# A change to a kernel

A Trainium2 kernel in raw Bass. Each change is traced through the code before it is run; then its result is given, and at the end why.

## The inputs

From the reference program:

~~~python
kernel_name = 'mk_cond_seq_d4_seqx_r8_1734e7'
~~~

The reference program's inputs, by name, type and shape:

~~~text
x: float32 [64, 32, 256]
itok_B_17_1546: int32 [64]
itok_B_1_2: int32 [64]
_lenS: int32 [64]
L0_cond_Wq: float32 [256, 256]
L0_cond_Wk: float32 [256, 256]
L0_cond_Wv: float32 [256, 256]
L0_cond_Wp: float32 [256, 256]
L0_cond_bp: float32 [256]
L0_cond_cW1: float32 [256, 1024]
L0_cond_cb1: float32 [1024]
L0_cond_cW2: float32 [1024, 256]
L0_cond_cb2: float32 [256]
L0_cond_mW1: float32 [512, 1024]
L0_cond_mb1: float32 [1024]
L0_cond_mW2: float32 [1024, 256]
L0_cond_mb2: float32 [256]
L1_cond_W_down: float32 [3, 256, 128]
L1_cond_b_down: float32 [3, 128]
L1_cond_W_up: float32 [3, 128, 256]
L1_cond_b_up: float32 [3, 256]
L1_cond_gamma: float32 [3, 256]
L1_cond_beta: float32 [3, 256]
L2_cond_W_down: float32 [3, 256, 128]
L2_cond_b_down: float32 [3, 128]
L2_cond_W_up: float32 [3, 128, 256]
L2_cond_b_up: float32 [3, 256]
L2_cond_ln_w: float32 [3, 256]
L2_cond_ln_b: float32 [3, 256]
L3_cond_W_down: float32 [3, 256, 128]
L3_cond_b_down: float32 [3, 128]
L3_cond_W_up: float32 [3, 128, 256]
L3_cond_b_up: float32 [3, 256]
L3_cond_ln_w: float32 [3, 256]
L3_cond_ln_b: float32 [3, 256]
~~~

## The kernel

This version passes the check below. Parts that the changes do not touch are left out, as marked.

~~~python
from contextlib import ExitStack
import concourse.bass as bass
from concourse import mybir
F32 = mybir.dt.float32
F32R = mybir.dt.float32r
I32 = mybir.dt.int32
ALU = mybir.AluOpType
ACT = mybir.ActivationFunctionType
AX = mybir.AxisListType
P = 128
B, T, V = 64, 32, 256
H = 4 * V
KD = 128
ROLES, LAYERS = 3, 3
VB = V // P
HB = H // P
Q = P // T
GT = 4
GR = GT * P
GB = GT * Q
NG = B // GB
AHEAD = 2
GROUPS = ((0, GR), (GR, GR), (2 * GR, GR), (3 * GR, GR // 2), (3 * GR + GR // 2, GR // 2))
NM = len(GROUPS)
WIN = P // T
NW = B // WIN
MIXED = (4, 5)
MIXED_AT = MIXED[0] * WIN
MIXED_BATCHES = len(MIXED) * WIN
WAVES = {1: (0, 1, 2, 3), 2: (4, 5, 6, 7), 3: (8, 9, 10, 11), 4: (12, 13)}
LAST = (14, 15)
# ... lines 32 to 37 stand in the diff
NCHUNK = 10
STAGES = 6
EARLY = 3
AW = 2 * V + 1
def build(nc, x, codes, roles, Wq, Wk, Wv, Wp, bp, cW1, cb1, cW2, cb2, mW1, mb1, mW2, mb2, adapters, out):
    x_rows = x.rearrange("b t v -> (b t) v")
    out_rows = out.rearrange("b t v -> (b t) v")
    with ExitStack() as ctx:
        def sb(name, shape, dt=F32, scope=ctx):
            return scope.enter_context(nc.sbuf_tensor(name, shape, dt))
        def sem(name):
            return ctx.enter_context(nc.semaphore(name))
        bank = [ctx.enter_context(nc.psum_tensor(f"bank{i}", [P, GR], F32)) for i in range(8)]
        ident = sb("ident", [P, P])
# ... lines 52 to 58 stand in the diff
        CB1, MB1, BP, CB2, MB2 = 0, 8, 16, 18, 20
        packed_w = nc.dram_tensor("packed_w", (P, ROLES * LAYERS, AW), F32).ap()
        packed_rows = nc.dram_tensor("packed_rows", (ROLES, LAYERS, 2, V), F32).ap()
        xT = sb("xT", [P, VB, NG * GR])
# ... lines 63 to 74 left out
        with ExitStack() as scope:
            first_attention = Attention(0, (4, 5), scope)
            fold = sb("fold", [P, 2, VB, V], scope=scope)
# ... lines 78 to 84 left out
            own_id = sb("own_id", [P, P], scope=scope)
            role_id = sb("role_id", [B, ROLES], scope=scope)
            earlier = sb("earlier", [B, B], scope=scope)
            bias_rows = sb("bias_rows", [22, P], scope=scope)
# ... lines 89 to 92 left out
            rk = sb("rk", [B, 2, B + 1], scope=scope)
# ... lines 94 to 101 left out
            onehot = sb("onehot", [B, B], scope=scope)
# ... lines 103 to 131 left out
        cms = sb("cms", [P, VB, GR])
# ... lines 133 to 135 left out
        h_hi = sb("h_hi", [P, 2, GR], F32R)
        h_lo = sb("h_lo", [P, 2, GR], F32R)
# ... lines 138 to 142 left out
        class Last:
            def __init__(self, n, sum_bank, turn_bank):
# ... lines 145 to 158 left out
                self.xT_ready = sem(f"last_xT_ready{n}")
# ... lines 160 to 164 left out
                self.rstd_ready = sem(f"last_rstd_ready{n}")
                self.centred = sem(f"last_centred{n}")
# ... lines 167 to 172 stand in the diff
            return c_hi[:, cols] if cols.stop <= MW1 else m_hi[:, cols.start - MW1:cols.stop - MW1]
        def low(cols):
            return c_lo[:, cols] if cols.stop <= MW1 else m_lo[:, cols.start - MW1:cols.stop - MW1]
        roles_in = sem("roles_in")
        code_in = sem("code_in")
        bias_in = sem("bias_in")
# ... lines 179 to 192 left out
        sorted_ready = sem("sorted_ready")
# ... lines 194 to 196 left out
        roles_known = sem("roles_known")
        bias_turned = sem("bias_turned")
        bias_ready = sem("bias_ready")
# ... lines 200 to 206 left out
        folded = sem("folded")
        fold_ready = sem("fold_ready")
# ... lines 209 to 214 stand in the diff
        y_ready = sem("y_ready")
        scores_done = sem("scores_done")
# ... lines 217 to 219 left out
        pd_clear = sem("pd_clear")
# ... lines 221 to 223 left out
        at_done = sem("at_done")
        at_hi_ready = sem("at_hi_ready")
        at_lo_ready = sem("at_lo_ready")
# ... lines 227 to 231 left out
        cms_copied = sem("cms_copied")
        cms_hi_ready = sem("cms_hi_ready")
        cms_lo_ready = sem("cms_lo_ready")
# ... lines 235 to 242 stand in the diff
        def mm3(pe, o, w_hi_ap, w_lo_ap, r_hi_ap, r_lo_ap, first, last):
            pe.matmul(o, w_hi_ap, r_hi_ap, start=first, stop=False)
# ... lines 245 to 253 left out
        def quarter(q):
            return slice(q * T, (q + 1) * T)
        def two(ap):
            return ap.rearrange("p (k m) -> p k m", k=2)
        PRIMED = 1
        SOFTMAX_STEPS = 4
        core = [("H", 0), ("H", 1)]
# ... lines 261 to 265 left out
        core += [("D", 2 * HB - 2), ("D", 2 * HB - 1), ("F", 0)]
        ATTENTION = {0: {("H", 10): ("X", 2), ("H", 11): ("Y", 2), ("H", 13): ("S", 2), ("H", 14): ("P", 2),
                         ("H", 15): ("Z", 2)},
# ... lines 269 to 280 stand in the diff
            return [(w, at // 4) for w, at in turns(wave, spot) if at % 4 == 1 and 0 <= at // 4 < LAYERS]
        def downs(wave, spot):
            return [(w, at // 4) for w, at in turns(wave, spot) if at % 4 == 0 and 0 <= at // 4 < LAYERS]
        def norms(wave, spot):
            return [(w, at // 4) for w, at in turns(wave, spot) if at % 4 == 2 and 0 <= at // 4 < LAYERS]
        def starts(wave, spot):
            return [w for w, at in turns(wave, spot) if at == 0]
# ... lines 288 to 294 stand in the diff
        for wave in WAVES:
            for spot in range(SPOTS):
                for kind, w, layer in ([("U", *u) for u in ups(wave, spot)] + [("D", *d) for d in downs(wave, spot)] +
                                       [("S", w, 0) for w in starts(wave, spot)] +
                                       [("T", *t) for t in turned(wave, spot)]):
# ... lines 300 to 318 left out
        def w_is_in(engine, w, layer):
            if w in MIXED:
                engine.wait_ge(mixed_in[MIXED.index(w)], 16 * WIN * (layer + 1))
            else:
# ... lines 323 to 332 stand in the diff
            sp.dma_start(roles_i[:, 0:B], roles.partition_broadcast(B)).then_inc(roles_in, 16)
            for n, w in enumerate((Wq, Wk, Wv, Wp)):
                sp.dma_start(raw[:, n, :, :], w.rearrange("(k p) m -> p k m", p=P)).then_inc(raw_in[n], 16)
            for at, n, b in ((CB1, 8, cb1), (MB1, 8, mb1), (BP, 2, bp), (CB2, 2, cb2), (MB2, 2, mb2)):
                sp.dma_start(bias_rows[at:at + n, :], b.rearrange("(j p) -> j p", p=P)).then_inc(bias_in, 16)
            n = 0
            for w, k in ((cW1, 1), (cW2, 4), (mW1, 1), (mW2, 4)):
# ... lines 340 to 347 stand in the diff
                        .then_inc(stage_in[n % STAGES], 16)
                    n += 1
            assert n == NCHUNK
            for layer, (wd, bd, wu, bu, gamma, beta) in enumerate(adapters):
                sp.dma_start(acol_rows[3 * layer:3 * layer + 3, :], bd).then_inc(adapter_in, 16)
                if layer > 0:
                    at = 9 + 6 * (layer - 1)
                    sp.dma_start(acol_rows[at:at + 6, :], bu.rearrange("r (k p) -> (r k) p", p=P)).then_inc(adapter_in, 16)
# ... lines 356 to 368 left out
            sp.dma_start(packed_rows[:, LAYERS - 1, 1, :], adapters[-1][5]).then_inc(rows_packed, 16)
            sp.wait_ge(brow_summed, 1)
# ... lines 371 to 373 left out
            sp.wait_ge(down_bias_ready, 2)
            for layer in range(LAYERS):
                sp.dma_start(w4[:, :, layer, 2 * V:AW],
# ... lines 377 to 383 stand in the diff
            sp.wait_ge(rows_packed, 16 * 2 * LAYERS)
            sp.wait_ge(weights_packed, 16 * 4 * LAYERS)
# ... lines 386 to 394 left out
            def load_up_bias(o, which, n, counter):
                sp.dma_start(o, adapters[0][3][bass.ds(which, 1), :].to_broadcast([n, V])).then_inc(counter, 16)
            roles_of = {}
            def window_weights(w, layer):
                slot, k = slot_of(w), item(w, layer)
                if layer == 0:
                    roles_of[w] = ([role(MIXED[0] + WIN * MIXED.index(w) + q) for q in range(WIN)] if w in MIXED
# ... lines 402 to 408 stand in the diff
                    for q in range(WIN):
                        load_w(batch_w(w, layer, q), roles_of[w][q], layer, mixed_in[MIXED.index(w)])
                else:
                    if k >= 2:
                        sp.wait_ge(slot.x_ready, k if w - SLOTS in MIXED and layer == 0 else k - 1)
# ... lines 414 to 435 left out
            def last_rows():
                for n, w in enumerate(LAST):
                    sp.dma_start(last[n].rows[:, :, :, :].rearrange("p l n v -> p (l n v)"),
                                 packed_rows.rearrange("r l n v -> r (l n v)")[bass.ds(roles_of[w][0], 1), :]
                                 .to_broadcast([P, LAYERS * 2 * V])).then_inc(last[n].loaded, 16)
# ... lines 441 to 446 left out
            last_weights()
# ... lines 448 to 453 stand in the diff
                      allow_small_or_imprecise_dtypes=True).then_inc(id_consts, 1)
            pool.iota(own_id[:, :], [[0, P]], base=0, channel_multiplier=1,
# ... lines 456 to 458 left out
            pool.memset(ident[:, :], 0.0).then_inc(consts_zero, 1)
# ... lines 460 to 473 left out
            def gather(g):
# ... lines 475 to 481 stand in the diff
                                        bounds_check=B * T - 1, oob_is_err=False).then_inc(counter, 16)
# ... lines 483 to 508 left out
            for layer in range(LAYERS):
                for tail in last:
# ... lines 511 to 523 stand in the diff
            act.dma_start(roles_i[:, B:B + 1], roles.rearrange("(b a) -> b a", a=1)).then_inc(roles_in, 16)
            act.dma_start(code_col_i[:, :], codes.rearrange("(b a) -> b a", a=1)).then_inc(code_in, 16)
            def turned_weights(n):
                act.wait_ge(wT_turned, n + 1)
# ... lines 528 to 547 stand in the diff
                    act.wait_ge(shifted_ready, g + 1)
                    act.activation(a.expd[:, :, :], a.shifted[:, :, :], ACT.Exp, scale=float(V) ** -0.5)\
                        .then_inc(exp_ready, 1)
                if stage_name == "Z":
                    act.wait_ge(z_done, g + 1)
# ... lines 553 to 560 stand in the diff
                rows = slice(0, GROUPS[g][1])
                if step in ("H", "Hb"):
                    b = (CB1 if n < HB else MB1) + n % HB
                    act.wait_ge(hidden_done, 2 * HB * g + n + 1)
                    act.wait_ge(h_lo_ready, PRIMED + 2 * HB * g + max(n - 1, 0))
                    act.activation(h_full[:, n % 2, rows], bank[n % 2][:, rows], ACT.Gelu, bias=bias[:, b:b + 1])\
                        .then_inc(gelu_done, 1)
                    act.wait_ge(gelu_done, PRIMED + 2 * HB * g + n + 1)
                    act.wait_ge(h_used, PRIMED + 2 * HB * g + max(n - 1, 0))
                    act.activation(h_hi[:, n % 2, rows], h_full[:, n % 2, rows], ACT.Copy).then_inc(h_hi_ready, 1)
                if step == "C":
                    for vb in range(VB):
                        act.wait_ge(cms_copied, VB * g + vb + 1)
                        act.activation(cms_hi[:, vb, rows], cms[:, vb, rows], ACT.Copy).then_inc(cms_hi_ready, 1)
            def after(wave, spot):
                for w, layer in downs(wave, spot):
# ... lines 577 to 581 left out
                    if w in MIXED:
                        for q in range(WIN):
                            ins = act.activation(window_h[:, n % 2, quarter(q)], bank[b][:, quarter(q)], ACT.Gelu,
                                                 bias=batch_w(w, layer, q)[:, 2 * V:AW])
                    else:
                        ins = act.activation(window_h[:, n % 2, :], bank[b][:, 0:P], ACT.Gelu,
                                             bias=window_w(w, layer)[:, 2 * V:AW])
# ... lines 589 to 597 left out
            def last_part(stage_name, tail, layer):
                if stage_name == "turn":
                    act.wait_ge(tail.turned, layer + 1)
                    act.activation(tail.xT[:, :, :], two(tail.turn_bank[:, 0:V]), ACT.Copy).then_inc(tail.xT_ready, 1)
                if stage_name == "down":
                    act.wait_ge(tail.down_done, layer + 1)
                    act.activation(tail.h[:, :], tail.turn_bank[:, 0:P], ACT.Gelu,
                                   bias=tail.w[:, layer, 2 * V:AW]).then_inc(tail.h_ready, 1)
            turned_weights(0)
# ... lines 607 to 626 stand in the diff
                for step in core:
                    part(*step, g)
# ... lines 629 to 636 left out
                    if g == 0 and step == ("H", 6):
                        act.wait_ge(acol_turned, 1)
# ... lines 639 to 655 stand in the diff
            left_n = left_i[:, :].unsqueeze(1).to_broadcast([B, 3, ROLES])
            upto, before_own, any_role = (masks[:, n, :] for n in range(3))
            left_upto, left_before, left_all, all_before = (sums[:, n:n + 1] for n in range(4))
            own_left, pure, is_left, place = (rs[:, n:n + 1] for n in range(4))
# ... lines 660 to 685 left out
            dve.tensor_scalar(onehot[:, :], batch_id[:, :], place, None, ALU.is_equal).then_inc(onehot_ready, 1)
# ... lines 687 to 690 left out
            dve.wait_ge(rows_turned, 1)
# ... lines 692 to 700 stand in the diff
                                            bias[:, CB2 + vb:CB2 + vb + 1], ALU.is_equal, ALU.add)
                ins.then_inc(tables_ready, 1)
            def down_biases():
# ... lines 704 to 706 left out
                dve.tensor_tensor(dbias[:, ROLES:ROLES * LAYERS], acol[:, ROLES:ROLES * LAYERS],
                                  bank[7][:, 0:ROLES * (LAYERS - 1)], ALU.subtract).then_inc(down_bias_ready, 1)
            def chunks(first, last_chunk):
                for c in range(first, last_chunk):
                    cols = slice(c * CHUNK, (c + 1) * CHUNK)
                    dve.wait_ge(chunk_hi, c + 1)
                    dve.tensor_tensor(low(cols), stage[:, c % STAGES, :], high(cols).bitcast(F32),
                                      ALU.subtract).then_inc(chunk_lo, 1)
            def attention_part(stage_name, g):
                a = attention(g)
                if stage_name == "S":
                    link = linked(dve, softmax_step, SOFTMAX_STEPS * g)
                    dve.wait_ge(scores_done, g + 1)
                    scores = a.banks[0][:, 0:GT * T].rearrange("p (i t) -> p i t", t=T)
                    link(dve.tensor_reduce(a.row_max[:, :], scores, AX.X, ALU.max))
                    dve.tensor_tensor(a.shifted[:, :, :], scores, a.row_max[:, :].unsqueeze(2).to_broadcast([P, GT, T]),
                                      ALU.subtract).then_inc(shifted_ready, 1)
                if stage_name == "P":
                    link = linked(dve, softmax_step, SOFTMAX_STEPS * g + 1)
                    dve.wait_ge(exp_ready, g + 1)
                    link(dve.tensor_reduce(a.row_sum[:, 0, :], a.expd[:, :, :], AX.X, ALU.add))
                    link(dve.reciprocal(a.row_sum[:, 1, :], a.row_sum[:, 0, :]))
                    link(dve.tensor_tensor(a.expd[:, :, :], a.expd[:, :, :],
                                           a.row_sum[:, 1, :].unsqueeze(2).to_broadcast([P, GT, T]), ALU.mult))
                    dve.wait_ge(pd_clear, 2)
                    for q in range(Q):
                        ins = dve.transpose(a.pd[quarter(q), :, quarter(q)], a.expd[quarter(q), :, :])
                    ins.then_inc(pd_ready, 1)
                if stage_name == "B":
                    dve.wait_ge(at_hi_ready, VB * (g + 1))
                    for vb in range(VB):
                        dve.scalar_tensor_tensor(at_lo[:, g % 2, vb, :], a.banks[vb][:, :], bias[:, BP + vb:BP + vb + 1],
                                                 at_hi[:, g % 2, vb, :].bitcast(F32), ALU.add, ALU.subtract)\
                            .then_inc(at_lo_ready, 1)
            def part(step, n, g):
                first, size = GROUPS[g]
                rows, cols, batches = slice(0, size), slice(first, first + size), slice(first // T, (first + size) // T)
                if step in ("H", "Hb"):
                    dve.wait_ge(h_hi_ready, 2 * HB * g + n + 1)
                    dve.tensor_tensor(h_lo[:, n % 2, rows], h_full[:, n % 2, rows], h_hi[:, n % 2, rows].bitcast(F32),
                                      ALU.subtract).then_inc(h_lo_ready, 1)
                if step == "C":
                    dve.wait_ge(h_used, PRIMED + 2 * HB * g + HB)
# ... lines 750 to 756 stand in the diff
                        dve.wait_ge(cms_hi_ready, VB * (g + 1))
                        dve.tensor_tensor(cms_lo[:, vb, rows], cms[:, vb, rows], cms_hi[:, vb, rows].bitcast(F32),
                                          ALU.subtract).then_inc(cms_lo_ready, 1)
                if step == "H" and n - HB - 2 in range(VB):
                    vb = n - HB - 2
                    dve.tensor_tensor(xT[:, vb, cols], xT[:, vb, cols], cms[:, vb, rows], ALU.add).then_inc(base_ready, 1)
                if step == "F":
# ... lines 764 to 771 stand in the diff
                            .then_inc(x1_ready, 1)
            def before(wave, spot):
                for w, layer in norms(wave, spot):
# ... lines 775 to 777 left out
                    dve.scalar_tensor_tensor(slot.x[:, :], slot.y[:, :], slot.rstd[:, :], slot.rows[:, 1, :],
                                             ALU.mult, ALU.add).then_inc(slot.x_ready, 1)
# ... lines 780 to 813 left out
            def last_centre(tail, layer):
# ... lines 815 to 818 left out
                dve.scalar_tensor_tensor(tail.y[:, :], tail.sum_bank[:, 0:V], tail.moments[:, 0:1],
                                         tail.rows[:, layer, 0, :], ALU.subtract, ALU.mult).then_inc(tail.centred, 1)
            def last_norm(tail, layer):
                dve.wait_ge(tail.centred, layer + 1)
# ... lines 823 to 830 stand in the diff
            attention_part("S", 0)
            attention_part("P", 0)
# ... lines 833 to 848 stand in the diff
                        after(g, SPOT[step])
                    if g == 0 and step in CHUNK_AT:
                        chunks(CHUNK_AT[step], CHUNK_AT[step] + 1)
                    if g == 0 and step == ("H", 7):
# ... lines 853 to 858 stand in the diff
            for layer in range(LAYERS):
# ... lines 860 to 866 left out
        def _(pe):
            pe.sem_inc(h_used, PRIMED)
            def turn_weights(n):
                pe.wait_ge(raw_in[n], 16)
                for eb in range(VB):
                    for db in range(VB):
                        ins = pe.transpose(bank[n][:, eb * V + db * P:eb * V + (db + 1) * P],
                                           raw[:, n, db, eb * P:(eb + 1) * P], ident[:, :])
                ins.then_inc(wT_turned, 1)
# ... lines 876 to 882 stand in the diff
            turn_weights(0)
# ... lines 884 to 890 left out
            pe.matmul(bank[6][:, 0:B], code_rep[:, :], onehot[:, :], start=True, stop=True)
            ends = MIXED_AT + MIXED_BATCHES
# ... lines 893 to 906 stand in the diff
                    pe.wait_ge(x_in[g], 16 * GT)
                    if g == 1:
                        pe.wait_ge(tables_ready, 1)
                    if g > 1:
                        pe.wait_ge(at_hi_ready, VB * (1 if g == 2 else 3))
                        pe.wait_ge(at_lo_ready, VB * (1 if g == 2 else 3))
                    for vb in range(VB):
                        for i in range(GT):
                            ins = pe.transpose(a.banks[vb][:, i * P:(i + 1) * P], a.xr[:, i, vb * P:(vb + 1) * P],
# ... lines 916 to 929 stand in the diff
                                at = i * P + q * T
                                ins = pe.matmul(a.banks[0][quarter(q), i * T:(i + 1) * T], a.yz[:, k, at:at + T],
                                                xT[:, k, bass.ds(first + at, T)], start=(k == 0), stop=(k == VB - 1))
                    ins.then_inc(scores_done, 1)
                if stage_name == "Z":
                    pe.wait_ge(pd_ready, g + 1)
                    for vb in range(VB):
                        for i in range(GT):
                            ins = pe.matmul(a.banks[vb][:, i * P:(i + 1) * P], a.xr[:, i, vb * P:(vb + 1) * P],
                                            a.pd[:, i, :], start=True, stop=True)
                    ins.then_inc(z_done, 1)
                if stage_name == "A":
                    pe.wait_ge(z_ready, VB * (g + 1))
                    for ob in range(VB):
# ... lines 944 to 950 stand in the diff
                    for r in range(ROLES):
                        at = ROLES * (layer - 1) + r
# ... lines 953 to 957 left out
            def part(step, n, g):
                first, size = GROUPS[g]
                rows, own, ring = slice(0, size), slice(first % GR, first % GR + size), first // GR % 2
                if step in ("H", "Ha", "Hb"):
# ... lines 962 to 972 left out
                    if n == HB and step == "Hb":
                        for k in ks:
                            cols = slice(w + k * H, w + k * H + P)
# ... lines 976 to 984 left out
                    for k in ks:
                        cols = slice(w + k * H + j * P, w + k * H + (j + 1) * P)
# ... lines 987 to 989 left out
                    if step != "Ha":
                        ins.then_inc(hidden_done, 1)
# ... lines 992 to 1011 stand in the diff
                for w, layer in ups(wave, spot):
                    n, b = order["U", w, layer], bank_of("D", w)
                    pe.wait_ge(emptied[b], use["D", w, layer] + 1)
                    if use["U", w, layer]:
                        pe.wait_ge(emptied[6], use["U", w, layer])
# ... lines 1017 to 1070 left out
            def last_residual(n, layer):
                tail = last[n]
                pe.wait_ge(tail.x_ready, layer + 1)
                pe.matmul(tail.sum_bank[:, 0:V], ident[:, :], tail.x[:, :], start=True, stop=False)
# ... lines 1075 to 1083 left out
            def last_up(n, layer):
                tail = last[n]
# ... lines 1086 to 1101 stand in the diff
            for g in range(NM):
                for step in core:
# ... lines 1104 to 1110 left out
                    if g == 0 and step == ("H", 6):
                        pe.wait_ge(at_hi_ready, VB * AHEAD)
                        pe.wait_ge(at_lo_ready, VB * AHEAD)
                        pe.wait_ge(adapter_in, 16 * ADAPTER_DMAS)
                        pe.transpose(bank[6][:, 0:21], acol_rows[:, :], ident[0:21, 0:21]).then_inc(acol_turned, 1)
                    if g == 0 and step == ("H", 7):
                        down_biases()
                    if step in ATTENTION.get(g, {}):
# ... lines 1119 to 1125 stand in the diff
                last_down(n, 0)
                last_first_sum(n)
# ... lines 1128 to 1130 left out
            for layer in range(1, LAYERS):
                last_turn(0, layer)
# ... lines 1133 to 1141 stand in the diff
            ("W_down", "b_down", "W_up", "b_up", "ln_w", "ln_b")]
_INS = ["x", "itok_B_17_1546", "itok_B_1_2"] + ["L0_cond_" + n for n in (
# ... lines 1144 to 1162 left out
~~~

## The check

Each version is built for the chip and then run in the instruction-level simulator with its race detector on. The run must end, and the outputs must be finite and agree with the reference within bounds. A version can fail by a data race, a semaphore race, a deadlock, NaN or inf, wrong values, a read of memory that it has not written, or a refusal by the build. The simulator fills memory that was never written with NaN and refuses most reads of bytes that still belong to an earlier tile. The race detector takes semaphore waits and drains, with what follows from them, as order. Queue order serves between TensorE's matmuls and transposes, except in the row-tile case below; on another engine it does not order a compute instruction's write after an earlier compute instruction's read, whatever the distance. It also counts as data races, when nothing orders them, two engines on one PSUM bank and 32-partition quadrant, reads included; two matmuls from different row tiles of one tiling mode into one bank and quadrant; and two Pool instructions in which different Q7 cores both read or both write the same 16 partitions, the cores being counted from each operand's start partition. A wait on an engine's compute instruction covers its earlier compute instructions. Most reads of SBUF or PSUM bytes last written under another tensor's name are refused, padding included.

## Change 1, to the kernel above

~~~diff
--- before.py
+++ after.py
@@ -32,6 +32,7 @@
 SLOTS = 4
 SPOTS = 14
 ROLE_COLS = NW - len(MIXED) + MIXED_BATCHES
+LAST_BATCHES = len(LAST) * WIN
 EPS = 1e-5
 CW1, CW2, MW1, MW2 = 0, 2 * H, 4 * H, 8 * H
 CHUNK = 1024
@@ -52,7 +53,7 @@
         feature_id = sb("feature_id", [P, VB])
         row_in_batch = sb("row_in_batch", [P, 1])
         row_idx = sb("row_idx", [P, NW], I32)
-        role_table = sb("role_table", [1, ROLE_COLS], I32)
+        role_table = sb("role_table", [1, ROLE_COLS + LAST_BATCHES], I32)
         cms_bias = sb("cms_bias", [P, VB, B])
         bias = sb("bias", [P, 22])
         minus_half = sb("minus_half", [P, 1])
@@ -167,6 +168,7 @@
                 self.x_ready = sem(f"last_x_ready{n}")
                 self.stored = sem(f"last_stored{n}")
         last = [Last(n, bank[n], bank[(4, 6)[n]]) for n in range(len(LAST))]
+        first_y = [bank[0], bank[1]]
         def attention(g):
             return second_attention if g == 1 else first_attention
         def high(cols):
@@ -209,6 +211,11 @@
         chunk_hi = sem("chunk_hi")
         chunk_lo = sem("chunk_lo")
         x_in = [sem(f"x_in{g}") for g in range(NG)]
+        first_rows_in = [sem(f"first_rows_in{t}") for t in range(GT)]
+        half_turned = sem("half_turned")
+        half_xT_ready = sem("half_xT_ready")
+        half_y_done = sem("half_y_done")
+        half_y_ready = sem("half_y_ready")
         xT_turned = sem("xT_turned")
         xT_ready = sem("xT_ready")
         y_done = sem("y_done")
@@ -235,8 +242,8 @@
         base_ready = sem("base_ready")
         mod_summed = sem("mod_summed")
         x1_ready = sem("x1_ready")
-        filled = {b: sem(f"filled{b}") for b in (4, 5, 6, 7)}
-        emptied = {b: sem(f"emptied{b}") for b in (4, 5, 6, 7)}
+        filled = {b: sem(f"filled{b}") for b in (6, 7)}
+        emptied = {b: sem(f"emptied{b}") for b in (6, 7)}
         mixed_in = [sem(f"mixed_in{w}") for w in MIXED]
         stage_in = [sem(f"stage_in{s}") for s in range(STAGES)]
         block = ctx.enter_context(nc.Block())
@@ -269,12 +276,12 @@
                      1: {("H", 2): ("A", 2), ("H", 3): ("B", 2), ("H", 4): ("X", 3), ("H", 5): ("Y", 3),
                          ("H", 6): ("S", 3), ("H", 7): ("P", 3), ("H", 11): ("Z", 3), ("H", 14): ("A", 3),
                          ("H", 15): ("B", 3)}}
-        CHUNK_AT = {("H", 2): 5, ("H", 3): 6, ("H", 4): 7, ("H", 5): 8, ("H", 6): 9}
+        CHUNK_AT = {("H", n): n + 2 for n in range(2, 8)}
         SPOT = {step: n for n, step in enumerate(
-            [("H", n) for n in range(2, HB)] + [("H", n) for n in range(HB + 2, 2 * HB)] +
-            [("D", 2 * HB - 2), ("F", 0)])}
+            [("H", n) for n in range(2, HB)] + [("Ha", HB + 1)] + [("H", n) for n in range(HB + 2, 2 * HB)] +
+            [("D", 2 * HB - 2)])}
         HALF = {step: n for n, step in enumerate(
-            [("D", n) for n in range(1, HB - 1)] + [("D", n) for n in range(HB + 1, 2 * HB - 2)])}
+            [("D", n) for n in range(1, HB - 1)] + [("Hb", HB + 1)] + [("D", n) for n in range(HB + 1, 2 * HB - 2)])}
         def turns(wave, spot):
             return [(w, spot - i) for i, w in enumerate(WAVES.get(wave, ()))]
         def ups(wave, spot):
@@ -288,7 +295,7 @@
         def turned(wave, spot):
             return [(w, at // 4 + 1) for w, at in turns(wave, spot) if at % 4 == 3 and 1 <= at // 4 + 1 < LAYERS]
         def bank_of(kind, w):
-            return {"U": 6, "T": 7, "S": 6 if w < SLOTS else 4, "D": 7 if w < SLOTS else 5}[kind]
+            return {"U": 6, "T": 7, "S": 6, "D": 7}[kind]
         use, order = {}, {}
         used = {b: 0 for b in filled}
         kinds = {k: 0 for k in "UDST"}
@@ -323,10 +330,22 @@
                 engine.wait_ge(slot_of(w).w_in[item(w, layer) % 2], 16 * w_loads(w, layer))
         def x1_needed(w):
             return PRIMED + VB * next(n + 1 for n, (first, rows) in enumerate(GROUPS) if (w + 1) * P <= first + rows)
+        def result_banks(g, n):
+            first = 4 if GROUPS[g][0] >= AHEAD * GR and n < HB else 2
+            return bank[first:first + VB]
         def columns(w):
             return slice(w * P, (w + 1) * P)
         def role_col(w):
             return w if w < MIXED[0] else w - len(MIXED) + MIXED_BATCHES
+        def store_batches(engine, of_last, quarters):
+            tail, n = last[of_last], ROLE_COLS + WIN * of_last
+            places = [engine.value_load(role_table[0:1, n + q:n + q + 1], min_val=0, max_val=B - 1) for q in quarters]
+            def go():
+                engine.wait_ge(tail.x_ready, LAYERS + 1)
+                for q, place in zip(quarters, places):
+                    engine.dma_start(out[bass.ds(place, 1), :, :].rearrange("b t v -> (b t) v"), tail.x[quarter(q), :])\
+                        .then_inc(tail.stored, 16)
+            return go
         ADAPTER_DMAS = LAYERS + (LAYERS - 1) * (2 + VB + 1)
         @block.sync
         def _(sp):
@@ -340,8 +359,9 @@
                 rows = w.rearrange("(c k p) m -> c p k m", k=k, p=P)
                 for c in range(rows.shape[0]):
                     if n == EARLY:
-                        for g in range(AHEAD):
-                            sp.wait_ge(x_in[g], 16 * GT)
+                        for t in range(GT):
+                            sp.wait_ge(first_rows_in[t], 16)
+                        sp.wait_ge(x_in[1], 16 * GT)
                     if n >= STAGES:
                         sp.wait_ge(chunk_lo, n - STAGES + 1)
                     sp.dma_start(stage[:, n % STAGES, :].rearrange("p (k m) -> p k m", k=k), rows[c])\
@@ -377,7 +397,7 @@
                              dbias[:, ROLES * layer:ROLES * (layer + 1)].rearrange("p (r a) -> p r a", a=1),
                              allow_slow_non_contiguous=True).then_inc(weights_packed, 16)
             sp.wait_ge(roles_known, 1)
-            sp.wait_ge(at_done, AHEAD)
+            sp.wait_ge(at_done, VB * AHEAD)
             sp.wait_ge(chunk_lo, NCHUNK)
             sp.wait_ge(fold_ready, 2)
             sp.wait_ge(tables_ready, 1)
@@ -402,7 +422,7 @@
                                    else [role(role_col(w))])
                 if w in MIXED:
                     if layer == 0:
-                        sp.wait_ge(at_done, NG)
+                        sp.wait_ge(at_done, VB * NG)
                         sp.wait_ge(slot.x_ready, k)
                     else:
                         sp.wait_ge(filled[6], use["U", w, layer - 1] + 1)
@@ -448,6 +468,11 @@
             for w, layer in ending:
                 window_rows(w, layer)
             last_rows()
+            stores = [store_batches(sp, n, range(WIN // 2)) for n in range(len(LAST))]
+            for go in stores:
+                go()
+            for tail in last:
+                sp.wait_ge(tail.stored, 16 * WIN)
         @block.gpsimd
         def _(pool):
             pool.iota(batch_id[:, :], [[1, B]], base=0, channel_multiplier=0,
@@ -475,7 +500,8 @@
                 for t in range(GT):
                     pool.indirect_dma_start(out=attention(g).xr[:, t, :], out_offset=None, in_=x_rows,
                                             in_offset=bass.IndirectOffsetOnAxis(ap=row_idx[:, g * GT + t:g * GT + t + 1],
-                                                                                axis=0)).then_inc(x_in[g], 16)
+                                                                                axis=0))\
+                        .then_inc(x_in[g] if g else first_rows_in[t], 16)
             def store(x_tile, w, counter):
                 pool.indirect_dma_start(out=out_rows, out_offset=bass.IndirectOffsetOnAxis(ap=row_idx[:, w:w + 1], axis=0),
                                         in_=x_tile[:, :], in_offset=None,
@@ -511,13 +537,8 @@
                     pool.wait_ge(tail.var_ready, layer + 1)
                     pool.tensor_tensor(tail.rstd[:, :], tail.var[:, :], minus_half[:, :], ALU.pow)\
                         .then_inc(tail.rstd_ready, 1)
-            for w, tail in zip(LAST, last):
-                pool.wait_ge(tail.x_ready, LAYERS + 1)
-                store(tail.x, w, tail.stored)
             for n, slot in enumerate(slots):
                 pool.wait_ge(slot.stored, 16 * len(range(n, LAST[0], SLOTS)))
-            for tail in last:
-                pool.wait_ge(tail.stored, 16)
         @block.scalar
         def _(act):
             act.sem_inc(gelu_done, PRIMED)
@@ -528,20 +549,31 @@
                 act.activation(wT[:, n, :, :], two(bank[n][:, :]), ACT.Copy).then_inc(wT_copied, 1)
             def folded_weights(n):
                 act.wait_ge(folded, n + 1)
-                act.activation(fold[:, n, :, :], two(bank[(3, 0)[n]][:, :]), ACT.Copy).then_inc(fold_ready, 1)
+                act.activation(fold[:, n, :, :], two(bank[3][:, :]), ACT.Copy).then_inc(fold_ready, 1)
             def chunks(first, last_chunk):
                 for c in range(first, last_chunk):
                     act.wait_ge(stage_in[c % STAGES], 16 * (c // STAGES + 1))
                     act.activation(high(slice(c * CHUNK, (c + 1) * CHUNK)), stage[:, c % STAGES, :], ACT.Copy)\
                         .then_inc(chunk_hi, 1)
+            def first_half(stage_name, n):
+                a, half_rows = attention(0), slice(n * GR // 2, (n + 1) * GR // 2)
+                if stage_name == "X":
+                    act.wait_ge(half_turned, n + 1)
+                    for vb in range(VB):
+                        act.activation(xT[:, vb, half_rows], a.banks[vb][:, half_rows], ACT.Copy).then_inc(half_xT_ready, 1)
+                if stage_name == "Y":
+                    act.wait_ge(half_y_done, n + 1)
+                    for vb in range(VB):
+                        act.activation(a.yz[:, vb, half_rows], first_y[vb][:, half_rows], ACT.Copy)\
+                            .then_inc(half_y_ready, 1)
             def attention_part(stage_name, g):
                 a = attention(g)
                 if stage_name == "X":
-                    act.wait_ge(xT_turned, g + 1)
+                    act.wait_ge(xT_turned, g)
                     for vb in range(VB):
                         act.activation(xT[:, vb, bass.ts(g, GR)], a.banks[vb][:, :], ACT.Copy).then_inc(xT_ready, 1)
                 if stage_name == "Y":
-                    act.wait_ge(y_done, g + 1)
+                    act.wait_ge(y_done, g)
                     for vb in range(VB):
                         act.activation(a.yz[:, vb, :], a.banks[vb][:, :], ACT.Copy).then_inc(y_ready, 1)
                 if stage_name == "S":
@@ -553,8 +585,8 @@
                     for vb in range(VB):
                         act.activation(a.yz[:, vb, :], a.banks[vb][:, :], ACT.Copy).then_inc(z_ready, 1)
                 if stage_name == "B":
-                    act.wait_ge(at_done, g + 1)
-                    for vb in range(VB):
+                    for vb in range(VB):
+                        act.wait_ge(at_done, VB * g + vb + 1)
                         act.activation(at_hi[:, g % 2, vb, :], a.banks[vb][:, :], ACT.Identity,
                                        bias=bias[:, BP + vb:BP + vb + 1]).then_inc(at_hi_ready, 1)
             def part(step, n, g):
@@ -607,20 +639,21 @@
             turned_weights(1)
             chunks(0, 2)
             folded_weights(0)
+            first_half("X", 0)
+            first_half("X", 1)
             turned_weights(2)
             act.wait_ge(bias_turned, 1)
             act.activation(bias[:, :], bank[3][:, 0:22], ACT.Copy).then_inc(bias_ready, 1)
-            attention_part("X", 0)
+            first_half("Y", 0)
+            first_half("Y", 1)
             folded_weights(1)
             chunks(2, 3)
-            attention_part("Y", 0)
+            attention_part("S", 0)
             attention_part("X", 1)
-            attention_part("S", 0)
             chunks(3, 4)
             attention_part("Y", 1)
+            attention_part("Z", 0)
             attention_part("S", 1)
-            attention_part("Z", 0)
-            chunks(4, 5)
             attention_part("B", 0)
             attention_part("Z", 1)
             for g in range(NM):
@@ -639,17 +672,23 @@
                         act.activation(acol[:, :], bank[6][:, 0:21], ACT.Copy).then_inc(acol_ready, 1)
                     if step in ATTENTION.get(g, {}):
                         attention_part(*ATTENTION[g][step])
+            act.wait_ge(roles_known, 1)
+            stores = [store_batches(act, n, range(WIN // 2, WIN)) for n in range(len(LAST))]
             for layer in range(LAYERS):
                 for tail in last:
                     if layer > 0:
                         last_part("turn", tail, layer)
                     last_part("down", tail, layer)
+            for go in stores:
+                go()
         @block.vector
         def _(dve):
             for counter in (h_lo_ready, x1_ready):
                 dve.sem_inc(counter, PRIMED)
             dve.wait_ge(id_consts, 3)
             dve.tensor_scalar(earlier[:, :], batch_id[:, :], own_id[0:B, 0:1], None, ALU.is_lt).then_inc(earlier_ready, 1)
+            for a in (first_attention, second_attention):
+                dve.memset(a.pd[:, :, :], 0.0).then_inc(pd_clear, 1)
             link = linked(dve, route_step, 0)
             neg, role_t = rk[:, 0, :], rk[:, 1, :]
             role_row, own_role = role_t[:, 0:B], role_t[:, B:B + 1]
@@ -692,9 +731,10 @@
             dve.wait_ge(row_ids, Q)
             dve.tensor_scalar(row_idx[:, :], bank[7][:, 0:NW], float(T), row_in_batch[:, :],
                               ALU.mult, ALU.add).then_inc(rows_known, 1)
+            def sorted_roles():
+                dve.wait_ge(sorted_ready, 1)
+                dve.tensor_copy(role_table[:, :], bank[6][0:1, B:B + ROLE_COLS + LAST_BATCHES]).then_inc(roles_known, 1)
             def sorted_tables():
-                dve.wait_ge(sorted_ready, 1)
-                dve.tensor_copy(role_table[:, :], bank[6][0:1, B:B + ROLE_COLS]).then_inc(roles_known, 1)
                 dve.wait_ge(bias_ready, 1)
                 for vb in range(VB):
                     ins = dve.tensor_scalar(cms_bias[:, vb, :], bank[6][:, 0:B], feature_id[:, vb:vb + 1],
@@ -750,7 +790,7 @@
                     for vb in range(VB):
                         dve.tensor_tensor(
                             cms[:, vb, rows].rearrange("p (b t) -> p b t", t=T),
-                            bank[2 + vb][:, rows].rearrange("p (b t) -> p b t", t=T),
+                            result_banks(g, 0)[vb][:, rows].rearrange("p (b t) -> p b t", t=T),
                             cms_bias[:, vb, batches].unsqueeze(2).to_broadcast([P, size // T, T]), ALU.add)\
                             .then_inc(cms_copied, 1)
                     for vb in range(VB):
@@ -764,8 +804,9 @@
                     dve.wait_ge(h_used, PRIMED + 2 * HB * (g + 1))
                     dve.wait_ge(base_ready, VB * (g + 1))
                     for vb in range(VB):
-                        dve.scalar_tensor_tensor(cms[:, vb, rows], bank[2 + vb][:, rows], bias[:, MB2 + vb:MB2 + vb + 1],
+                        dve.scalar_tensor_tensor(cms[:, vb, rows], result_banks(g, HB)[vb][:, rows], bias[:, MB2 + vb:MB2 + vb + 1],
                                                  xT[:, vb, cols], ALU.add, ALU.add).then_inc(mod_summed, 1)
+                if step == "E":
                     for vb in range(VB):
                         dve.wait_ge(mod_summed, VB * g + vb + 1)
                         dve.tensor_scalar(xT[:, vb, cols], cms[:, vb, rows], 0.0, 1.0, ALU.max, ALU.min)\
@@ -823,8 +864,8 @@
                 dve.wait_ge(tail.rstd_ready, layer + 1)
                 dve.scalar_tensor_tensor(tail.x[:, :], tail.y[:, :], tail.rstd[:, :], tail.rows[:, layer, 1, :],
                                          ALU.mult, ALU.add).then_inc(tail.x_ready, 1)
-            for a in (first_attention, second_attention):
-                dve.memset(a.pd[:, :, :], 0.0).then_inc(pd_clear, 1)
+            sorted_roles()
+            dve.wait_ge(first_rows_in[GT - 2], 16)
             chunks(0, 2)
             sorted_tables()
             chunks(2, 3)
@@ -833,16 +874,14 @@
             chunks(3, 4)
             attention_part("S", 1)
             attention_part("P", 1)
-            chunks(4, 5)
             attention_part("B", 0)
             for g in range(NM):
                 for step in core:
-                    if step == ("F", 0):
-                        part(*step, g)
                     if step in SPOT:
                         before(g, SPOT[step])
-                    if step != ("F", 0):
-                        part(*step, g)
+                    part(*step, g)
+                    if g > 0 and step == ("H", 0):
+                        part("E", 0, g - 1)
                     if g == 0 and step == ("H", 1):
                         attention_part("B", 1)
                     if step in SPOT:
@@ -853,6 +892,7 @@
                         down_biases()
                     if step in ATTENTION.get(g, {}):
                         attention_part(*ATTENTION[g][step])
+            part("E", 0, NM - 1)
             one, other = last
             last_sum(one)
             last_sum(other)
@@ -876,7 +916,7 @@
             def fold_weights(n, lhs, rhs):
                 for db in range(VB):
                     for eb in range(VB):
-                        ins = pe.matmul(bank[(3, 0)[n]][:, db * V:(db + 1) * V], lhs[:, eb, db * P:(db + 1) * P],
+                        ins = pe.matmul(bank[3][:, db * V:(db + 1) * V], lhs[:, eb, db * P:(db + 1) * P],
                                         rhs[:, eb, :], start=(eb == 0), stop=(eb == VB - 1))
                 ins.then_inc(folded, 1)
             pe.wait_ge(ident_ready, 1)
@@ -893,14 +933,27 @@
             for at, cols in ((0, slice(0, MIXED_AT, WIN)), (MIXED[0], slice(MIXED_AT, ends)),
                              (MIXED[0] + MIXED_BATCHES, slice(ends, B, WIN))):
                 n = len(range(B)[cols])
-                ins = pe.matmul(bank[6][0:1, B + at:B + at + n], rk[:, 1, B:B + 1], onehot[:, cols], start=True, stop=True)
-            ins.then_inc(sorted_ready, 1)
+                pe.matmul(bank[6][0:1, B + at:B + at + n], rk[:, 1, B:B + 1], onehot[:, cols], start=True, stop=True)
+            pe.matmul(bank[6][0:1, B + ROLE_COLS:B + ROLE_COLS + LAST_BATCHES], own_id[0:B, 0:1], onehot[:, B - LAST_BATCHES:B],
+                      start=True, stop=True).then_inc(sorted_ready, 1)
             pe.wait_ge(wT_copied, 2)
             fold_weights(0, wT[:, 0], wT[:, 1])
-            turn_weights(2)
-            pe.wait_ge(bias_in, 16 * 5)
-            pe.wait_ge(fold_ready, 1)
-            pe.transpose(bank[3][:, 0:22], bias_rows[:, :], ident[0:22, 0:22]).then_inc(bias_turned, 1)
+            def first_half(stage_name, n):
+                a, half_rows = attention(0), slice(n * GR // 2, (n + 1) * GR // 2)
+                if stage_name == "X":
+                    for i in range(n * GT // 2, (n + 1) * GT // 2):
+                        pe.wait_ge(first_rows_in[i], 16)
+                        for vb in range(VB):
+                            ins = pe.transpose(a.banks[vb][:, i * P:(i + 1) * P], a.xr[:, i, vb * P:(vb + 1) * P],
+                                               ident[:, :])
+                    ins.then_inc(half_turned, 1)
+                if stage_name == "Y":
+                    for ob in range(VB):
+                        for k in range(VB):
+                            pe.wait_ge(half_xT_ready, VB * n + k + 1)
+                            ins = pe.matmul(first_y[ob][:, half_rows], fold[:, 0, k, ob * P:(ob + 1) * P],
+                                            xT[:, k, half_rows], start=(k == 0), stop=(k == VB - 1))
+                    ins.then_inc(half_y_done, 1)
             def attention_part(stage_name, g):
                 a, first = attention(g), g * GR
                 if stage_name == "X":
@@ -916,14 +969,17 @@
                                                ident[:, :])
                     ins.then_inc(xT_turned, 1)
                 if stage_name == "Y":
-                    pe.wait_ge(xT_ready, VB * (g + 1))
+                    pe.wait_ge(xT_ready, VB * g)
                     for ob in range(VB):
                         for k in range(VB):
                             ins = pe.matmul(a.banks[ob][:, :], fold[:, 0, k, ob * P:(ob + 1) * P],
                                             xT[:, k, bass.ds(first, GR)], start=(k == 0), stop=(k == VB - 1))
                     ins.then_inc(y_done, 1)
                 if stage_name == "S":
-                    pe.wait_ge(y_ready, VB * (g + 1))
+                    if g == 0:
+                        pe.wait_ge(half_y_ready, 2 * VB)
+                    else:
+                        pe.wait_ge(y_ready, VB * g)
                     for i in range(GT):
                         for k in range(VB):
                             for q in range(Q):
@@ -944,7 +1000,7 @@
                         for k in range(VB):
                             ins = pe.matmul(a.banks[ob][:, :], fold[:, 1, k, ob * P:(ob + 1) * P], a.yz[:, k, :],
                                             start=(k == 0), stop=(k == VB - 1))
-                    ins.then_inc(at_done, 1)
+                        ins.then_inc(at_done, 1)
             def down_biases():
                 pe.wait_ge(acol_ready, 1)
                 for layer in range(1, LAYERS):
@@ -992,20 +1048,28 @@
                 if step == "D":
                     w, j = (CW2, n) if n < HB else (MW2, n - HB)
                     pe.wait_ge(h_hi_ready, 2 * HB * g + n + 1)
-                    if n == 0 and g > 0:
-                        pe.wait_ge(mod_summed, VB * g)
-                    if n == HB:
-                        pe.wait_ge(cms_copied, VB * (g + 1))
+                    results = result_banks(g, n)
+                    if n in (0, HB):
+                        if result_banks(g, 0)[0] is result_banks(g, HB)[0]:
+                            if n == HB:
+                                pe.wait_ge(cms_copied, VB * (g + 1))
+                            elif g > 0:
+                                pe.wait_ge(mod_summed, VB * g)
+                        elif n == HB:
+                            pe.wait_ge(mod_summed, VB * g)
+                        else:
+                            pe.wait_ge(at_lo_ready, VB * NG)
+                            pe.wait_ge(cms_copied, VB * g)
                     if g == 0 and n in (0, HB):
                         pe.wait_ge(chunk_lo, 4 if n == 0 else NCHUNK)
                     for ob in range(VB):
                         cols = slice(w + j * V + ob * P, w + j * V + (ob + 1) * P)
-                        pe.matmul(bank[2 + ob][:, rows], high(cols), h_hi[:, n % 2, rows], start=(j == 0), stop=False)
-                        pe.matmul(bank[2 + ob][:, rows], low(cols), h_hi[:, n % 2, rows], start=False, stop=False)
+                        pe.matmul(results[ob][:, rows], high(cols), h_hi[:, n % 2, rows], start=(j == 0), stop=False)
+                        pe.matmul(results[ob][:, rows], low(cols), h_hi[:, n % 2, rows], start=False, stop=False)
                     pe.wait_ge(h_lo_ready, PRIMED + 2 * HB * g + n + 1)
                     for ob in range(VB):
                         cols = slice(w + j * V + ob * P, w + j * V + (ob + 1) * P)
-                        ins = pe.matmul(bank[2 + ob][:, rows], high(cols), h_lo[:, n % 2, rows], start=False,
+                        ins = pe.matmul(results[ob][:, rows], high(cols), h_lo[:, n % 2, rows], start=False,
                                         stop=(j == HB - 1))
                     ins.then_inc(h_used, 1)
             def after(wave, spot):
@@ -1086,16 +1150,23 @@
                 pe.wait_ge(tail.h_ready, layer + 1)
                 pe.matmul(tail.sum_bank[:, 0:V], tail.h[:, :], tail.w[:, layer, V:2 * V],
                           start=False, stop=True).then_inc(tail.up_done, 1)
-            attention_part("X", 0)
+            first_half("X", 0)
+            turn_weights(2)
+            pe.wait_ge(bias_in, 16 * 5)
+            pe.wait_ge(fold_ready, 1)
+            pe.transpose(bank[3][:, 0:22], bias_rows[:, :], ident[0:22, 0:22]).then_inc(bias_turned, 1)
+            first_half("X", 1)
+            first_half("Y", 0)
+            first_half("Y", 1)
             pe.wait_ge(wT_copied, 3)
             pe.wait_ge(raw_in[3], 16)
+            pe.wait_ge(bias_ready, 1)
             fold_weights(1, wT[:, 2], raw[:, 3])
-            attention_part("Y", 0)
+            attention_part("S", 0)
             attention_part("X", 1)
-            attention_part("S", 0)
             attention_part("Y", 1)
+            attention_part("Z", 0)
             attention_part("S", 1)
-            attention_part("Z", 0)
             pe.wait_ge(fold_ready, 2)
             attention_part("A", 0)
             attention_part("Z", 1)
@@ -1119,7 +1190,7 @@
                         attention_part(*ATTENTION[g][step])
             pe.wait_ge(x1_ready, PRIMED + VB * NM)
             pe.wait_ge(gelu_done, PRIMED + 2 * HB * NM)
-            pe.wait_ge(emptied[4], used[4])
+            pe.wait_ge(cms_copied, VB * NM)
             pe.wait_ge(emptied[6], used[6])
             for n, tail in enumerate(last):
                 pe.wait_ge(tail.loaded, 16 * 3)
@@ -1133,9 +1204,9 @@
                 last_residual(0, layer)
                 last_down(0, layer)
                 last_turn(1, layer)
-                last_residual(1, layer)
                 last_up(0, layer)
                 last_down(1, layer)
+                last_residual(1, layer)
                 last_up(1, layer)
 _ADAPTER = [("W_down", "b_down", "W_up", "b_up", "gamma", "beta"),
             ("W_down", "b_down", "W_up", "b_up", "ln_w", "ln_b"),
~~~

### Trace

1. The diff, in order.
- `LAST_BATCHES` = 2·4 = 8; `role_table` grows from [1,22] to [1,30] (ROLE_COLS = 16−2+8).
- `first_y` = bank 0, bank 1. New semaphores `first_rows_in[0..3]` and four `half_*`.
- `filled`/`emptied` only for banks 6, 7; `bank_of` sends S to 6, D to 7.
- `CHUNK_AT` covers chunks 4..9; `SPOT` and `HALF` are re-keyed.
- `result_banks`, `store_batches` are new.
- SP: waits on `first_rows_in`, `at_done` scaled by VB, final stores.
- Pool: gather 0 counts per tile; last stores removed.
- ACT: both folds from bank 3, `first_half`, shifted counts, new order, stores.
- DVE: `pd` memset earlier, `sorted_roles` split off, step "E", new order.
- PE: fold into bank 3, extra matmul into bank 6, `first_half`, per-block `at_done`, D waits, new order, final wait.

2. Counts. `xT_turned`, `y_done`: group 0 no longer increments, so group g is the g-th increment; ACT waits `g`. `xT_ready`, `y_ready`: PE waits `VB * g` = 2, 4, 6, met after both copies of group g. `at_done`: two per group; ACT waits 1,2 for g=0 and 7,8 for g=3; SP waits 4 and 8. ACT reads bank[vb] after ob=vb while PE writes the other bank. These agree. Each `first_rows_in[t]` has one DMA, waited at 16.

3. Chunks. ACT and DVE do 0..3 up front, then H2..H7 give 4..9: ten in all. SP issues chunk 9 after `chunk_lo` ≥ 4, reached before the loop. The PE wait for the mW1 chunks (lines 962 to 972) is left out.

4. Bank 3 for the second fold. Writers: `fold_weights(0)`, the bias transpose, `fold_weights(1)`. ACT reads fold 0, then `fold_ready` 1 lets the bias transpose go; ACT copies bias, `bias_ready` 1; the new `pe.wait_ge(bias_ready, 1)` precedes `fold_weights(1)`. The banks of `second_attention` are left out. If bank 3 is one, PE's X(1) would need ACT's `folded_weights(1)` first: PE S(0) waits `half_y_ready` 4 only, and ACT does `folded_weights(1)` after `first_half("Y", 1)`. X(1) waits `x_in[1]` and `tables_ready`; neither covers it. That `tables_ready` wait guards DVE's read of bank 6, which suggests banks 6 and 7; the printed lines do not settle this.

5. `first_y`, banks 0 and 1, Y stage. ACT read them in `turned_weights(0/1)`; PE waited `wT_copied` 2 before fold 0. Half 0 writes columns 0:256, half 1 columns 256:512 of the same banks.
PE order: Y(0) waits `half_xT_ready` 1, 2, increments `half_y_done` 1; Y(1) waits `half_xT_ready` 3, 4, writes bank 0 then bank 1.
ACT order: X0, X1, `turned_weights(2)`, bias copy, then `first_half("Y", 0)`: waits `half_y_done` 1 and reads bank 0 and bank 1, columns 0:256, all 128 partitions.
Is ACT's read of half 0 ordered with PE's write of half 1? PE Y(1) waits only on `half_xT_ready`, which ACT raises before Y(0) in its queue. PE has no wait on `half_y_ready` until S(0). ACT Y(0) waits only for `half_y_done` 1, which the Y(1) matmuls follow. Neither side orders the other. The Trainium skill, "PSUM — Partial Sum Buffer", states that two engines on one bank and quadrant collide even at disjoint columns, and the check counts this as a data race.

6. X stage, banks 4 and 5 (`Attention(0, (4, 5), scope)`). PE X(0) writes columns 0:256 of both banks, `half_turned` 1. ACT X(0) waits for it and reads those columns. PE X(1) writes columns 256:512 of the same banks. Between them PE has `raw_in[2]`, `bias_in`, `fold_ready` 1, and `first_rows_in[2]`, `[3]`. `fold_ready` 1 comes from `folded_weights(0)`, which ACT runs before `first_half("X", 0)`, so it does not cover that read. `first_rows_in` comes from Pool's gathers, which depend on `row_idx`, not on ACT's X(0). No wait on `half_xT_ready` stands before X(1). ACT X(0) waits only on `half_turned` 1. So ACT's read of bank 4 columns 0:256 and PE's transposes into bank 4 columns 256:512 are unordered, on all four quadrants. This is the same bank conflict as step 5, met earlier in the run. The rule concerns order, not timing, so it holds on every schedule.

7. Deadlock before that point? DVE: `sorted_roles()` waits `sorted_ready`, which PE gives before fold 0; `first_rows_in[2]` depends on Pool only; `chunks(0, 2)` needs ACT's chunks, which need SP's first two stage loads, issued before `n == EARLY`. `sorted_tables` waits `bias_ready`, which ACT gives after X1, which needs PE X(1), which needs only `fold_ready` 1 and gathers. No cycle appears.

8. New bank 6 matmul. Output columns 64+22 = 86 to 94, partition 0; `own_id[0:64, 0:1]` is the batch index (iota, channel multiplier 1); `onehot[:, 56:64]` picks the batches of windows 14 and 15. Same K=64 rows as its neighbours. PE's order after the `own_id` write comes through `onehot`, made by DVE after `id_consts` 3; the PE wait is left out. DVE copies 30 columns, all written.

9. Early `pd` memset. It runs after `earlier`; `pd_clear` 2 is still waited before the transposes into `pd`. Whether `second_attention.pd` aliases routing tensors is left out.

10. `result_banks`. Groups 0, 1 use banks 2, 3 throughout; groups 2, 3, 4 (start ≥ 1024) use 4, 5 for n < 8. First use at g=2 waits `at_lo_ready` 8 (DVE's last read) and `cms_copied` 4; DVE's B follows `at_hi_ready`, covering ACT. At n=8, `mod_summed` 2g covers F(g−1)'s read of banks 2, 3. The final `cms_copied` 10 frees bank 4 for `last[0].turn_bank`.

11. Step "E". E(g−1) runs after H0 of g on DVE, waits `mod_summed` 2g−1 and 2g, and reads `cms`. C(g) later writes `cms` on the same engine; only a wait on a later DVE instruction would order it. `h_used` follows PE's wait on `h_lo_ready` for later H steps, which covers E.

12. Stores. SP takes quarters 0, 1, ACT quarters 2, 3; indices 22+4n+q ≤ 29. `tail.stored` reaches 64 from four DMAs; SP waits 64, the full count. The destinations are distinct batches.

13. Weighing. Counts, bank 3 reuse and result banks close on printed lines. Two faults are certain: ACT reading banks 4/5 in `first_half("X", 0)` against PE's `first_half("X", 1)` transposes (step 6), and the same on banks 0/1 in the Y stage (step 5). The X pair comes first. The forecast is a data race through a PSUM bank conflict.

Verdict before the run: it fails with a data race (chance of passing: 6 in 100).

### Result

The version failed with a data race.

~~~text
PsumBankConflict: PSUM bank conflict (core 0): PE WRITE(bank4) and the earlier Activation READ(bank4) both use PSUM bank 4, partitions 0-31, and nothing orders them: the earlier instruction is Activation instruction #8 and engine PE is only synchronized with Activation instructions through #7.
Prior Instruction I-1555 : ACT Activation wait:S[half_turned]>=1 out=[dt.float32@xT_set:[[4096, 128], [1, 256]]] in=[dt.float32@bank4_set:[[512, 128], [1, 256]], 0, 1, 0] func=ActivationFunctionType.Copy  update:S[half_xT_ready]++1
Current Instruction I-3605 :  PE Matmult wait:S[first_rows_in2]>=16 out=[dt.float32@bank4_set+256:[[512, 128], [1, 128]]] in=[dt.float32@ident_set:[[128, 128], [1, 128]], dt.float32@xr0_set+512:[[1024, 128], [1, 128]]] start_tensor_calc=True stop_tensor_calc=True is_transpose=True tile_size=(128, 128) tile_position=(0, 0) 
~~~

## Trying a fix

Step 6 found this fault: the Activation READ(bank4), instruction #8, is the copy behind `half_turned` 1; the PE WRITE at bank4_set+256 is the second half's transpose, synchronized only through #7. Step 5's `first_y` repeats it. One bank per half cures both without making PE wait.

~~~diff
--- before.py
+++ after.py
@@ -561,9 +561,10 @@
                     act.wait_ge(half_turned, n + 1)
                     for vb in range(VB):
-                        act.activation(xT[:, vb, half_rows], a.banks[vb][:, half_rows], ACT.Copy).then_inc(half_xT_ready, 1)
+                        act.activation(xT[:, vb, half_rows], a.banks[n][:, bass.ts(vb, GR // 2)], ACT.Copy)\
+                            .then_inc(half_xT_ready, 1)
                 if stage_name == "Y":
                     act.wait_ge(half_y_done, n + 1)
                     for vb in range(VB):
-                        act.activation(a.yz[:, vb, half_rows], first_y[vb][:, half_rows], ACT.Copy)\
+                        act.activation(a.yz[:, vb, half_rows], first_y[n][:, bass.ts(vb, GR // 2)], ACT.Copy)\
                             .then_inc(half_y_ready, 1)
             def attention_part(stage_name, g):
@@ -945,5 +946,6 @@
                         pe.wait_ge(first_rows_in[i], 16)
                         for vb in range(VB):
-                            ins = pe.transpose(a.banks[vb][:, i * P:(i + 1) * P], a.xr[:, i, vb * P:(vb + 1) * P],
+                            at = vb * GR // 2 + i % (GT // 2) * P
+                            ins = pe.transpose(a.banks[n][:, at:at + P], a.xr[:, i, vb * P:(vb + 1) * P],
                                                ident[:, :])
                     ins.then_inc(half_turned, 1)
@@ -952,5 +954,5 @@
                         for k in range(VB):
                             pe.wait_ge(half_xT_ready, VB * n + k + 1)
-                            ins = pe.matmul(first_y[ob][:, half_rows], fold[:, 0, k, ob * P:(ob + 1) * P],
+                            ins = pe.matmul(first_y[n][:, bass.ts(ob, GR // 2)], fold[:, 0, k, ob * P:(ob + 1) * P],
                                             xT[:, k, half_rows], start=(k == 0), stop=(k == VB - 1))
                     ins.then_inc(half_y_done, 1)
~~~

Half 0 now lives in banks 4 and 0, half 1 in banks 5 and 1; two blocks of 256 columns fill each bank's 512 exactly. PE's second half never meets ACT's read of the first. `half_y_ready` 4 still precedes `S(0)`, and the accumulation groups within a bank run one after another. The remaining risk is a second fault hidden behind this early stop, in the stores or in step E; the printed lines show none. Chance of passing: 77 in 100.

The patched version failed with a data race.

~~~text
RaceCondition: Single-core race (core 0)
WRITE(cms) without proper synchronization with prior op READ(stage) which is DVE instruction #72, but this WRITE is only synchronized with DVE instructions through #71.
Prior Instruction I-2582 : DVE TensorTensor wait:S[chunk_hi]>=10 out=[dt.float32r@m_lo_set+5120:[[6144, 128], [1, 1024]]] in=[dt.float32@stage_set+3072:[[6144, 128], [1, 1024]], dt.float32@m_hi_set+5120:[[6144, 128], [1, 1024]]] op=AluOpType.subtract  update:S[chunk_lo]++1
Current Instruction I-2588 : DVE TensorTensor wait:S[h_used]>=9 out=[dt.float32@cms_set:[[1024, 128], [1, 512]]] in=[dt.float32@bank2_set:[[512, 128], [1, 512]], dt.float32@cms_bias_set:[[128, 128], [1, 16], [0, 32]]] op=AluOpType.add  update:S[cms_copied]++1
~~~

### A second try, on top of the first

The bank conflict is gone; the run now shows a fault it hid. DVE instruction #72, I-2582, is chunk 9's subtraction (`chunk_hi` 10), reading slot 9 % 6 = 3 of `stage`, hence stage_set+3072. The new `CHUNK_AT` puts it at ("H", 7), after that step's `h_lo` write; before, it ran at ("H", 6). I-2588 is step C writing `cms` behind `h_used` 1 + 8 = 9. That count is PE's D step 7, whose `h_lo_ready` wait covers DVE only through the write just before chunk 9, hence #71. The message shows `cms` sharing bytes with `stage`, and DVE's queue does not order a write after a read. Step C needs `chunk_lo` at `NCHUNK`; waiting there keeps the new chunk schedule and, through `cms_copied`, also orders ACT's copies from `cms`.

~~~diff
--- before.py
+++ after.py
@@ -789,4 +789,6 @@
                 if step == "C":
                     dve.wait_ge(h_used, PRIMED + 2 * HB * g + HB)
+                    if g == 0:
+                        dve.wait_ge(chunk_lo, NCHUNK)
                     for vb in range(VB):
                         dve.tensor_tensor(
~~~

`chunk_lo` ends at exactly 10, and chunk 9 precedes step C in DVE's own queue, so the wait must be met and cannot deadlock. It covers chunk 9's read of `stage`, and through `chunk_hi` ACT's read of it too. Later groups do not touch `stage`. What remains unseen is everything after the first step C: the moved step E, the new result banks and the stores split between SP and ACT, which look ordered on the printed lines. Chance of passing: 77 in 100.

The patched version passed the check.

The pass confirms that the two repairs together suffice in the simulator; the patched version was not run on a chip. It cures both faults: the halves share no bank, and the added wait orders a real reuse of bytes. It gives up no part of the change. The `first_y` hunk was never tested alone. The first forecast looked for a hidden fault "in the stores or in step E"; it lay in `CHUNK_AT`.

## Why change 1 failed

The check counts two unordered engines on one PSUM bank and quadrant as a race, whatever the columns. In the kernel before the change, ACT waited on `xT_turned`, raised after all of a group's transposes, so PE had finished writing when ACT read.

The second rule, also the check's: on an engine other than TensorE, queue order does not hold a compute instruction's write behind an earlier compute instruction's read. On such an engine, a compute instruction's write to bytes that an earlier compute instruction read needs a wait or a drain, or order that follows from one, that covers the last read.

On a chip the results would be at risk whenever the two overlap in time: the Trainium skill, "PSUM — Partial Sum Buffer", reports a collision error and wrong reads for disjoint columns of one bank and quadrant (not run here).

The trace in hindsight. The verdict was right, and step 6 decided it. The pair in step 5, on banks 0 and 1, follows from the code, but no run reported it: the first run stopped earlier, and the patch mended both pairs at once.

The trace missed the second fault. Step 3 counted the chunks and moved on, without asking what the later place of chunk 9 does to the reuse of `stage`. Step 11 had the rule for `cms` but applied it to step E alone; that `cms` shares bytes with `stage` stands in no printed line and came out with the second message. Step 11 is also false in "only a wait on a later DVE instruction would order it": a wait on E's own `x1_ready` would do as well.

Step 13 is false where it says that bank 3 reuse closes on printed lines: step 4 left X(1) against bank 3 unsettled, because the banks of `second_attention` are left out, and "banks 6 and 7" was a guess. Steps 3, 8 and 9 also rested on left-out lines. The patched version leaves the folds in `bank[3]`, the bank 6 matmul and the early `pd` memset as they were, and its pass bears them out in the simulator.

Step 7 is false in "needs only `fold_ready` 1 and gathers": PE reaches X(1) only after its waits on `raw_in[2]` and `bias_in` as well, which step 6 lists; SP issues those loads before its first wait, so the finding of no cycle is not touched. Its "depends on Pool only" is false too: the gathers read `row_idx`, which DVE writes; that write stands before `sorted_roles()` in DVE's queue, so this adds no cycle either.

To carry over. When a PSUM stage is split into halves so that another engine copies one while PE fills the next, check that the halves lie in different banks or different quadrants, or that PE's writes are ordered after the copy; different columns of one bank and quadrant still conflict. When a read is moved later in an engine's queue, check again every wait that let its bytes be reused.
